# A change to a kernel

A Trainium2 kernel in Tile for eight cores. Each change is traced through the code before it is run; then its result is given, and at the end why.

## The inputs

From the reference program:

~~~python
kernel_name = 'mk_xattn_ffn_d1_seqx_r4_c7e211'
~~~

The reference program's inputs, by name, type and shape, before any split over the cores:

~~~text
x: bfloat16 [4, 512, 1024]
ctx_4096: bfloat16 [4, 64, 1024]
L0_xattn_Wq: bfloat16 [1536, 1024]
L0_xattn_Wk: bfloat16 [384, 1024]
L0_xattn_Wv: bfloat16 [384, 1024]
L0_xattn_Wo: bfloat16 [1024, 1536]
L0_ffn_w_gate: bfloat16 [2752, 1024]
L0_ffn_w_up: bfloat16 [2752, 1024]
L0_ffn_w_down: bfloat16 [1024, 2752]
~~~

## The kernel

This version passes the check below.

~~~python
from contextlib import ExitStack
from concourse import mybir, bass
from concourse.masks import make_identity
from concourse.libnrt import PhysicalAddress, get_dma_mask_from_physical, logical_to_physical_core_id
BF = mybir.dt.bfloat16
F32 = mybir.dt.float32
I8 = mybir.dt.int8
ALU = mybir.AluOpType
AF = mybir.ActivationFunctionType
X = mybir.AxisListType.X
POOL = mybir.EngineType.Pool
SCALE = 96.0 ** -0.5
GROUPS = [list(range(8))]
def input_shard_spec():
    eight = ("core_a", "core_b", "hbm")
    return {
        "x": (("core_a", "core_b"), None, None),
        "ctx_4096": (("core_a", "core_b"), None, None),
        "L0_xattn_Wq": ("hbm", None),
        "L0_xattn_Wk": ("hbm", None),
        "L0_xattn_Wv": ("hbm", None),
        "L0_xattn_Wo": (eight, None),
        "L0_ffn_w_gate": (eight, None),
        "L0_ffn_w_up": (eight, None),
        "L0_ffn_w_down": (eight, None),
    }
def kernel(tc, ins, outs):
    nc = tc.nc
    out = outs[0]
    x, ctx = ins["x"], ins["ctx_4096"]
    Wq, Wk, Wv, Wo = (ins["L0_xattn_" + n] for n in ("Wq", "Wk", "Wv", "Wo"))
    Wg, Wu, Wd = (ins["L0_ffn_w_" + n] for n in ("gate", "up", "down"))
    V, S, G, T = nc.vector, nc.scalar, nc.gpsimd, nc.tensor
    es = ExitStack()
    P0 = es.enter_context(tc.sbuf_pool(name="p0", bufs=1))
    idt = P0.tile([128, 128], BF, name="idt")
    make_identity(nc, idt[:])
    half = P0.tile([128, 1], F32, name="half")
    G.memset(half[:], -0.5)
    gu_all = [P0.tile([128, 8, 8, 344], BF, name="gu_all%d" % i) for i in range(2)]
    x1 = [P0.tile([128, 1024], F32, name="x1_%d" % c) for c in range(2)]
    xqT = [P0.tile([128, 8, 128], BF, name="xqT%d" % c) for c in range(2)]
    sx = [P0.tile([128, 1], F32, name="sx%d" % c) for c in range(2)]
    wsend = [P0.tile([128, 2752], BF, name="ws%d" % i) for i in range(2)]
    dsend = P0.tile([128, 22, 128], BF, name="dsend")
    def ln_sums(pool, src):
        st = pool.tile([128, 12], F32, name="bnst", bufs=3)
        V.bn_stats(st[:, 0:6], src[:, 0:512])
        V.bn_stats(st[:, 6:12], src[:, 512:1024])
        return st
    def ln_stats(pool, st):
        mv = pool.tile([128, 4], F32, name="bnmv", bufs=4)
        V.bn_aggr(mv[:, 0:2], st[:])
        V.tensor_scalar(mv[:, 2:3], mv[:, 1:2], 1e-5, None, ALU.add)
        G.tensor_tensor(mv[:, 3:4], mv[:, 2:3], half[:], ALU.pow)
        return mv
    def ln_norm(mv, src, dst):
        V.tensor_scalar(dst, src, mv[:, 0:1], mv[:, 3:4], ALU.subtract, ALU.mult)
    def absmax_scale(pool, am, s):
        n = s.shape[0]
        inv = pool.tile([128, 1], F32, name="inv", bufs=4)
        V.tensor_scalar(s, am, 1.0 / 127.0, 1e-8, ALU.mult, ALU.max)
        V.reciprocal(inv[0:n, :], s)
        return inv[0:n, :]
    def copy(eng, dst, src):
        if eng == "s":
            S.copy(dst, src)
        else:
            V.tensor_copy(dst, src)
    ae = ExitStack()
    A = ae.enter_context(tc.sbuf_pool(name="att", bufs=1))
    wo_all = A.tile([128, 8, 12, 128], BF, name="wo_all")
    aorecv = [A.tile([128, 1536], BF, name="aorecv%d" % c) for c in range(2)]
    wosend = A.tile([128, 12, 128], BF, name="wosend")
    qT = A.tile([128, 8, 512], BF, name="qT")
    kT = A.tile([128, 2, 576], BF, name="kT")
    v = A.tile([128, 4, 2, 98], BF, name="v")
    vc = A.tile([128, 2, 2, 98], BF, name="vc")
    kTc = A.tile([128, 2, 2, 128], BF, name="kTc")
    ones = A.tile([128, 128], BF, name="ones")
    aq = A.tile([128, 8], F32, name="aq")
    ak = A.tile([128, 2], F32, name="ak")
    xo = A.tile([128, 2, 1024], BF, name="xo")
    ee = ExitStack()
    e2 = ExitStack()
    E2 = e2.enter_context(tc.sbuf_pool(name="early2", bufs=1, side="right"))
    L1 = e2.enter_context(tc.sbuf_pool(name="loop", bufs=1, side="right"))
    E = ee.enter_context(tc.sbuf_pool(name="early", bufs=1, side="right"))
    aos = L1.tile([128, 3072], BF, name="aos")
    aosend = [aos[:, q * 768:(q + 1) * 768] for q in range(4)]
    atb = [L1.tile([128, 1024], BF, name="at%d" % i) for i in range(3)]
    nmz = [L1.tile([128, 4, 97], BF, name="nmz%d" % i) for i in range(2)]
    pe1 = ExitStack()
    PE1 = pe1.enter_context(tc.psum_pool(name="ps1", bufs=1))
    pid = nc.sync.partition_id()
    G.memset(vc[:], 0.0)
    G.memset(vc[0:64, 0, :, 96:97], 1.0)
    G.memset(vc[64:128, 1, :, 96:97], 1.0)
    G.memset(v[:, :, :, 96:97], 1.0)
    G.memset(ones[:], 1.0)
    G.memset(kTc[:], 0.0)
    for e in range(2):
        G.memset(kTc[96:97, :, e, 64 * e:64 * e + 64], 1.0)
    G.memset(kT[96:97], 1.0)
    G.memset(dsend[:, 21, :], 0.0)
    V.memset(qT[96:97], 0.0)
    scratch = gu_all[1][:].rearrange("p r k o -> p (r k o)")
    def slot(i):
        return scratch[:, i * 1024:(i + 1) * 1024]
    def load(a, *parts):
        for (r0, n, w, src) in parts:
            nc.sync.dma_start(out=a[r0:r0 + n, 0:w], in_=src)
        return a
    def bank():
        return PE1.tile([128, 512], F32, name="bk", bufs=8)
    def transpose_blocks(mk, src, rows, dst, ncol=8, evict="s"):
        t = mk()[:].bitcast(BF).rearrange("p (k r) -> p k r", k=8)
        for k in range(ncol):
            T.transpose(t[:, k, 0:rows], src[0:rows, k * 128:(k + 1) * 128], idt[0:rows, 0:rows])
        if dst is not None:
            copy(evict, dst, t[:, 0:ncol, 0:rows])
    xnT = E.tile([128, 8, 640], BF, name="xnT")
    wkT = aos[:, 0:1536].rearrange("p (k r) -> p k r", k=8)
    wvT = aos[:, 1536:3072].rearrange("p (k r) -> p k r", k=8)
    xt, wkv, wq = {}, {}, {}
    def load_x(t):
        xt[t] = load(slot(t), (0, 128, 1024, x[0, t * 128:(t + 1) * 128, :]))
    def load_kv(i, g):
        wkv[2 * i + g] = load(slot(5 + 2 * i + g), (0, 96, 1024, (Wk, Wv)[i][g * 96:(g + 1) * 96, :]))
    def load_q(i):
        g, j = i // 3, i % 3
        r0 = (4 * g + 3) * 96 + 32 * j
        wq[i] = load(slot(9 + i), (0, 96, 1024, Wq[(4 * g + j) * 96:(4 * g + j + 1) * 96, :]), (96, 32, 1024, Wq[r0:r0 + 32, :]))
    gu_nat = [[scratch[:, 16896 + t * 1024:17920 + t * 1024] for t in range(3)],
              [scratch[:, 19968:20992]] + [t[:] for t in atb[1:]]]
    dn_nat = E2.tile([128, 2752], BF, name="dn")
    wo_nat = scratch[:, 15360:16896]
    def load_gu(wi, t):
        load(gu_nat[wi][t], (0, 128 if t < 2 else 88, 1024, (Wg, Wu)[wi][t * 128:min(344, t * 128 + 128), :]))
    load_x(0)
    load_kv(0, 0)
    load_x(1)
    load_kv(0, 1)
    load_x(2)
    load_q(0)
    load_x(3)
    load_q(1)
    cx = load(slot(4), (0, 64, 1024, ctx[0]), (64, 64, 1024, ctx[0]))
    load_gu(0, 0)
    load_gu(0, 1)
    load_kv(1, 0)
    load_gu(0, 2)
    load_kv(1, 1)
    load(wo_nat, (0, 128, 1536, Wo[:, :]))
    load_q(2)
    load_gu(1, 0)
    load_q(3)
    load_gu(1, 1)
    load_gu(1, 2)
    load_q(4)
    load_q(5)
    load(dn_nat, (0, 128, 2752, Wd[:, :]))
    for c in range(2):
        nc.sync.dma_start(out=xo[:, c, :], in_=x[0, bass.ds((pid % 2) * 128 + c * 256, 128), :])
    def x_trans(t):
        transpose_blocks(bank, xt[t], 128, xnT[:, :, t * 128:(t + 1) * 128], evict="ssvv"[t])
    def prep_kv(i, wT, ev, gs=(0, 1)):
        for g in gs:
            transpose_blocks(bank, wkv[2 * i + g], 96, wT[:, :, g * 96:(g + 1) * 96], evict=ev)
    wqT = {}
    wq_store = [xqT[0][:], xqT[1][:], x1[0][:].bitcast(BF)[:, 0:1024].rearrange("p (k r) -> p k r", k=8),
                x1[1][:].bitcast(BF)[:, 0:1024].rearrange("p (k r) -> p k r", k=8)]
    def wq_trans(i):
        wqT[i] = wq_store[i % 4]
        transpose_blocks(bank, wq[i], 128, wqT[i], evict="s")
    qps = {}
    def q_proj(i, mk=None, ks=(0, 8), evict=True):
        g, j = i // 3, i % 3
        if ks[0] == 0:
            qps[i] = (mk or bank)()
        ps = qps[i]
        for k in range(*ks):
            T.matmul(ps[:], lhsT=wqT[i][:, k, :], rhs=xnT[:, k, 0:512], start=k == 0, stop=k == 7)
        if ks[1] == 8 and evict:
            q_evict(i)
    def q_evict(i):
        g, j, ps = i // 3, i % 3, qps[i]
        V.tensor_scalar(qT[32 * j:32 * j + 32, 4 * g + 3, :], ps[96:128, :], SCALE, None, ALU.mult)
        S.activation(qT[0:96, 4 * g + j, :], ps[0:96, :], AF.Copy, scale=SCALE)
        for hd in ((4 * g + j,) if j < 2 else (4 * g + 3, 4 * g + 2)):
            absmax(aq[0:96, hd:hd + 1], qT[0:96, hd, :])
    def absmax(dst, src):
        V.tensor_reduce(out=dst, in_=src, axis=X, op=ALU.max, apply_absolute_value=True)
    psc = []
    def k_proj(g):
        if g == 0:
            psc.append(bank())
        ps = bank()
        lt = [wkT[:, k, g * 96:g * 96 + 96] for k in range(8)]
        for k in range(8):
            T.matmul(ps[0:96, :], lhsT=lt[k], rhs=xnT[:, k, 0:512], start=k == 0, stop=k == 7)
        for k in range(8):
            T.matmul(psc[0][0:96, g * 64:g * 64 + 64], lhsT=lt[k], rhs=xnT[:, k, 512:576], start=k == 0, stop=k == 7)
        V.tensor_copy(kT[0:96, g, 0:512], ps[0:96, :])
        if g == 1:
            kc = psc[0][0:96, 0:128].rearrange("p (g n) -> p g n", g=2)
            V.tensor_copy(kT[0:96, :, 512:576], kc)
            for e in range(2):
                S.copy(kTc[0:96, :, e, 64 * e:64 * e + 64], kc)
            for h in range(2):
                absmax(ak[0:96, h:h + 1], kT[0:96, h, :])
    def v_proj(t):
        ps = bank()
        for k in range(8):
            T.matmul(ps[:, 0:192], lhsT=xnT[:, k, t * 128:(t + 1) * 128], rhs=wvT[:, k, :], start=k == 0, stop=k == 7)
        pv = ps[:, 0:192].rearrange("p (g d) -> p g d", g=2)
        if t < 4:
            S.copy(v[:, t, :, 0:96], pv)
        else:
            S.copy(vc[0:64, 0, :, 0:96], pv[0:64])
            S.copy(vc[64:128, 1, :, 0:96], pv[64:128])
    def scales(a, rows, widths):
        am = E.tile([128, 4], F32, name="wam", bufs=4)
        for i, (t, w) in enumerate(zip(a, widths)):
            V.tensor_reduce(out=am[0:rows, i:i + 1], in_=t[0:rows, 0:w], axis=X, op=ALU.max, apply_absolute_value=True)
        if len(a) > 1:
            V.tensor_reduce(out=am[0:rows, 3:4], in_=am[0:rows, 0:len(a)], axis=X, op=ALU.max)
        m = am[0:rows, 3:4] if len(a) > 1 else am[0:rows, 0:1]
        s = am[0:rows, 3:4]
        return s, absmax_scale(E, m, s)
    def requant(a, rows, n, s, inv, eng, qeng=None):
        i8 = E2.tile([128, 1024], I8, name="wi8", bufs=2)
        if qeng is None:
            S.activation(i8[0:rows, 0:n], a[0:rows, 0:n], AF.Copy, scale=inv)
        else:
            qeng.tensor_scalar(i8[0:rows, 0:n], a[0:rows, 0:n], inv, None, ALU.mult)
        dq = E2.tile([128, 1024], BF, name="wdq", bufs=4)
        eng.tensor_scalar(dq[0:rows, 0:n], i8[0:rows, 0:n], s, None, ALU.mult)
        return dq
    dqs = {}
    gus = {}
    def scale_gu(wi, t):
        rows = 128 if t < 2 else 88
        gus[wi, t] = scales([gu_nat[wi][t]], rows, [1024])
    def quant_gu(wi, t):
        rows = 128 if t < 2 else 88
        a = gu_nat[wi][t]
        s, inv = gus[wi, t] if (wi, t) in gus else scales([a], rows, [1024])
        dqs[wi, t] = requant(a, rows, 1024, s, inv, V)
    def trans_gu_evict(wi, t, ps, ev):
        rows = 128 if t < 2 else 88
        snd = wsend[wi][:].rearrange("p (k r) -> p k r", k=8)
        copy(ev, snd[:, :, t * 128:t * 128 + rows], ps[:].bitcast(BF).rearrange("p (k r) -> p k r", k=8)[:, :, 0:rows])
    def trans_gu(wi, t, mk=None, ev=None):
        rows = 128 if t < 2 else 88
        snd = wsend[wi][:].rearrange("p (k r) -> p k r", k=8)
        transpose_blocks(mk or bank, dqs[wi, t], rows, snd[:, :, t * 128:t * 128 + rows], evict=ev or "svv"[t])
    def trans_wo_a():
        transpose_blocks(bank, wo_nat[:, 0:1024], 128, wosend[:, 0:8, :], evict="s")
    def trans_wo_b():
        transpose_blocks(bank, wo_nat[:, 1024:1536], 128, wosend[:, 8:12, :], ncol=4)
    dn = [dn_nat[:, c0:c0 + w] for (c0, w) in ((0, 1024), (1024, 1024), (2048, 704))]
    dns = []
    dnam = []
    def max_dn(i):
        if i == 0:
            dnam.append(L1.tile([128, 4], F32, name="wam"))
        absmax(dnam[0][:, i:i + 1], dn[i])
        if i == 2:
            s = dnam[0][:, 3:4]
            V.tensor_reduce(out=s, in_=dnam[0][:, 0:3], axis=X, op=ALU.max)
            dns.extend((s, absmax_scale(L1, s, s)))
    def quant_dn(i):
        w = dn[i].shape[1]
        dqs["d", i] = requant(dn[i], 128, w, dns[0], dns[1], V, V)
    def trans_dn(i, mk, eng="s"):
        dq = dqs["d", i]
        t = mk[:, 0:512].bitcast(BF).rearrange("p (k r) -> p k r", k=8)
        nb = dn[i].shape[1] // 128
        for k in range(nb):
            T.transpose(t[:, k, :], dq[:, k * 128:(k + 1) * 128], idt[:])
        if i == 2:
            T.transpose(t[0:64, nb, :], dq[:, 640:704], idt[:])
        copy(eng, dsend[:, 8 * i:8 * i + nb, :], t[:, 0:nb, :])
        if i == 2:
            S.copy(dsend[0:64, 21, :], t[0:64, nb, :])
    def bound(ps):
        pr = L1.tile([128, 8], BF, name="pr")
        m = L1.tile([128, 1], F32, name="bound")
        flag = L1.tile([128, 1], mybir.dt.int32, name="flag")
        for g in range(2):
            V.tensor_scalar(pr[0:96, 4 * g:4 * g + 4], aq[0:96, 4 * g:4 * g + 4], ak[0:96, g:g + 1], None, ALU.mult)
        T.matmul(ps[:, 0:8], lhsT=ones[0:96, :], rhs=pr[0:96, :], start=True, stop=True)
        V.tensor_reduce(out=m[:], in_=ps[:, 0:8], axis=X, op=ALU.max)
        V.tensor_scalar(flag[:], m[:], 64.0, None, ALU.is_le)
        return flag
    PE_, DVE_, ACT_ = mybir.EngineType.PE, mybir.EngineType.DVE, mybir.EngineType.Activation
    def guard(flag, ps):
        bounded = nc.values_load(flag[0:1, 0:1], engines=[PE_, DVE_])
        with tc.If(bounded == 0, preferred_fallthrough_block=False):
            for nm in nmz:
                V.memset(nm[:], 0.0)
            for hd in range(8):
                g, nm = hd // 4, nmz[hd % 2]
                for q in range(4):
                    lt = qT[0:96, hd, q * 128:(q + 1) * 128]
                    part = L1.tile([128, 2], F32, name="part", bufs=2)
                    for i, ks in enumerate((slice(0, 512), slice(512, 576))):
                        w = ks.stop - ks.start
                        T.matmul(ps[:, 0:w], lhsT=lt, rhs=kT[0:96, g, ks], start=True, stop=True)
                        V.tensor_reduce(out=part[:, i:i + 1], in_=ps[:, 0:w], axis=X, op=ALU.max)
                    V.tensor_reduce(out=nm[:, q, 96:97], in_=part[:], axis=X, op=ALU.max, negate=True)
                for q in range(4):
                    T.matmul(ps[0:97, q * 128:(q + 1) * 128], lhsT=nm[:, q, :], rhs=idt[:], start=True, stop=True)
                V.tensor_copy(qT[96:97, hd, :], ps[96:97, :])
    with tc.manual_schedule(engines={PE_, DVE_, POOL}):
        mv = [None] * 4
        for t in range(4):
            st = ln_sums(E, xt[t])
            mv[t] = ln_stats(E, st)
            if t < 2:
                nb = E.tile([128, 1], F32, name="nb", bufs=2)
                G.tensor_scalar(nb[:], mv[t][:, 0:1], mv[t][:, 3:4], -1.0, ALU.mult, ALU.mult)
                S.activation(xt[t], xt[t], AF.Identity, scale=mv[t][:, 3:4], bias=nb[:])
            if t == 0:
                prep_kv(0, wkT, "s")
            if t == 3:
                ln_norm(mv[2], xt[2], xt[2])
        ln_norm(mv[3], xt[3], xt[3])
        x_trans(0)
        wq_trans(0)
        for t in range(1, 4):
            x_trans(t)
        transpose_blocks(bank, cx, 128, xnT[:, :, 512:640], evict="s")
        wq_trans(1)
        scale_gu(0, 0)
        scale_gu(0, 1)
        scale_gu(0, 2)
    region = tc.manual_schedule(engines={PE_, POOL})
    region.__enter__()
    quant_gu(0, 0)
    quant_gu(0, 1)
    k_proj(0)
    quant_gu(0, 2)
    prep_kv(1, wvT, "s")
    k_proj(1)
    wq_trans(2)
    q_proj(0)
    trans_gu(0, 0)
    trans_gu(0, 1)
    wq_trans(3)
    quant_gu(1, 0)
    q_proj(1)
    trans_gu(0, 2)
    with tc.collective(replica_groups=GROUPS, shared_outs=[gu_all[0][:]], sems=1, stream="gate") as c1:
        inc = c1.remote_dma_broadcast_einops(
            gu_all[0][:].rearrange("p r k o -> p r (k o)"), wsend[0][:], remote_sem=c1.sems[0], repeat="R p f -> S p R f")
        c1.wait_inc(c1.sems[0], inc, acquire=[gu_all[0][:]])
    quant_gu(1, 1)
    wq_trans(4)
    q_proj(2)
    quant_gu(1, 2)
    wq_trans(5)
    q_proj(3)
    q_proj(4)
    region.__exit__(None, None, None)
    ordered = tc.manual_schedule(engines={PE_, POOL, DVE_, ACT_})
    ordered.__enter__()
    q_proj(5)
    for t in range(4):
        v_proj(t)
    trans_wo_a()
    trans_wo_b()
    v_proj(4)
    flag = bound(bank())
    late = []
    for t in range(2):
        late.append(bank())
        transpose_blocks(lambda: late[t], dqs[1, t], (128, 128, 88)[t], None)
    guard(flag, bank())
    for t in range(2):
        trans_gu_evict(1, t, late[t], "v")
    cc_cm = tc.collective(
        replica_groups=GROUPS,
        shared_outs=[wo_all[:], gu_all[1][:], aorecv[0][:], aorecv[1][:]], sems=5)
    cc = cc_cm.__enter__()
    i_wo = cc.remote_dma_broadcast_einops(
        wo_all[:].rearrange("p r k o -> p r (k o)"), wosend[:].rearrange("p k o -> p (k o)"),
        remote_sem=cc.sems[0], repeat="R p f -> S p R f")
    cc.wait_inc(cc.sems[0], i_wo, acquire=[wo_all[:]])
    def bcast_up(hf):
        ks = slice(4 * hf, 4 * hf + 4)
        inc = cc.remote_dma_broadcast_einops(
            gu_all[1][:, :, ks, :].rearrange("p r k o -> p r (k o)"), wsend[1][:, 1376 * hf:1376 * hf + 1376],
            remote_sem=cc.sems[1 + hf], repeat="R p f -> S p R f")
        cc.wait_inc(cc.sems[1 + hf], inc, acquire=[gu_all[1][:, :, ks, :]])
    pe1.close()
    pse = ExitStack()
    PS = pse.enter_context(tc.psum_pool(name="ps2", bufs=1, reuse_waits="tile"))
    sT = [PS.tile([128, 1024], F32, name="sT0")]
    cps = PS.tile([128, 512], F32, name="cps")
    mps = [PS.tile([128, 512], F32, name="mp%d" % i) for i in range(2)][::-1]
    pv3 = [mps[0], PS.tile([128, 512], F32, name="pv"), mps[1]]
    sT.append(PS.tile([128, 1024], F32, name="sT1"))
    heads = [(c, g, j) for c in range(2) for g in range(2) for j in range(4)]
    at, atc = {}, {}
    def scores(t):
        c, g, j = heads[t]
        for b in range(4):
            T.matmul(sT[t % 2][:, b * 256:(b + 1) * 256], lhsT=kT[0:97, g, b * 128:(b + 1) * 128],
                     rhs=qT[0:97, 4 * g + j, c * 256:(c + 1) * 256], start=True, stop=True)
    def exps(t):
        at[t] = atb[t % 3][:].rearrange("p (b n) -> p b n", b=4)
        S.activation(atb[t % 3][:], sT[t % 2][:], AF.Exp)
    def scores_ctx(u):
        c, g, _ = heads[4 * u]
        for j in range(4):
            T.matmul(cps[:, (j // 2) * 256:(j // 2) * 256 + 256], lhsT=kTc[0:97, g, j % 2, :],
                     rhs=qT[0:97, 4 * g + j, c * 256:(c + 1) * 256], start=j % 2 == 0, stop=j % 2 == 1)
    def exps_ctx(u):
        atc[u] = E2.tile([128, 2, 256], BF, name="atc", bufs=2)
        S.activation(atc[u][:].rearrange("p b n -> p (b n)"), cps[:], AF.Exp)
    def pvs(t):
        c, g, j = heads[t]
        for q in range(2):
            o, qs = pv3[(t // 4 * 2 + q) % 3][:, 98 * j:98 * j + 97], slice(q * 128, (q + 1) * 128)
            for b in range(4):
                T.matmul(o, lhsT=at[t][:, b, qs], rhs=v[:, b, g, 0:97], start=b == 0, stop=False)
            T.matmul(o, lhsT=atc[t // 4][:, j // 2, qs], rhs=vc[:, j % 2, g, 0:97], start=False, stop=True)
    def norm(u):
        c, g, _ = heads[4 * u]
        for q in range(2):
            po = pv3[(2 * u + q) % 3][:, 0:392].rearrange("p (h d) -> p h d", h=4)
            rc = L1.tile([128, 4, 1], F32, name="rc", bufs=2)
            V.reciprocal(rc[:], po[:, :, 96:97])
            V.tensor_tensor(aosend[2 * c + q][:, g * 384:g * 384 + 384].rearrange("p (h d) -> p h d", h=4), po[:, :, 0:96],
                            rc[:].to_broadcast([128, 4, 96]), ALU.mult)
    def exchange(c):
        for arm in tc.SwitchCoreId([POOL], n=256):
            r = arm.logical % 8
            h = r % 2
            for tgt, par in ((r ^ 1, 1 - h), (r, h)):
                phys = logical_to_physical_core_id(arm.logical - r + tgt, arm.node_id_4, trn_type="TRN2")
                pa = PhysicalAddress.from_phys(phys, node_id=arm.node_id_4)
                cc.remote_dma(aorecv[c][:, 768 * h:768 * h + 768], aosend[2 * c + par], remote_sem=cc.sems[3 + c],
                              pid=pa.pnc, routing_id=pa.rid,
                              dma_engine_mask=get_dma_mask_from_physical(arm.pa.phys, phys))
        cc.wait_inc(cc.sems[3 + c], 32, acquire=[aorecv[c][:]])
    aoT = {}
    def ao_trans(c, c0, nb, mk, eng):
        if c0 == 0:
            aoT[c] = L.tile([128, 12, 128], BF, name="aoT", bufs=2)
        transpose_blocks(lambda: mk[:, 0:512], aorecv[c][:, c0 * 128:(c0 + nb) * 128], 128, aoT[c][:, c0:c0 + nb, :], ncol=nb, evict=eng)
    def wo_half(c, hf, ps, ks=(0, 12)):
        hs = slice(hf * 512, (hf + 1) * 512)
        for kk in range(*ks):
            T.matmul(ps[:, 0:512], lhsT=aoT[c][:, kk, :], rhs=wo_all[:, 4 * hf:4 * hf + 4, kk, :],
                     start=kk == 0, stop=kk == 11)
        if ks[1] == 12 and c == 0:
            residual(c, hf, ps)
    st2 = {}
    def residual(c, hf, ps):
        hs = slice(hf * 512, (hf + 1) * 512)
        V.tensor_tensor(x1[c][:, hs], ps[:, 0:512], xo[:, c, hs], ALU.add)
    def stats(c, hf):
        hs = slice(hf * 512, (hf + 1) * 512)
        if hf == 0:
            st2[c] = L.tile([128, 12], F32, name="bnst", bufs=2)
        V.bn_stats(st2[c][:, hf * 6:hf * 6 + 6], x1[c][:, hs])
    xq = {}
    def ln2(c):
        xc = L.tile([128, 1024], F32, name="xc", bufs=1)
        mv = L.tile([128, 4], F32, name="bnmv", bufs=2)
        V.bn_aggr(mv[:, 0:2], st2[c][:])
        V.tensor_scalar(mv[:, 2:3], mv[:, 1:2], 1e-5, None, ALU.add)
        G.tensor_tensor(mv[:, 3:4], mv[:, 2:3], half[:], ALU.pow)
        ln_norm(mv, x1[c][:], xc[:])
        am = L.tile([128, 1], F32, name="xam", bufs=2)
        V.tensor_reduce(out=am[:], in_=xc[:], axis=X, op=ALU.max, apply_absolute_value=True)
        inv = absmax_scale(L, am[:], sx[c][:])
        i8 = E2.tile([128, 1024], I8, name="wi8", bufs=2)
        xq[c] = wsend[c][:, 0:1024]
        for hs in (slice(0, 512), slice(512, 1024)):
            S.activation(i8[:, hs], xc[:, hs], AF.Copy, scale=inv)
            V.tensor_copy(xq[c][:, hs], i8[:, hs])
    def xq_trans(c, mk):
        transpose_blocks(mk, xq[c], 128, xqT[c][:], evict="v")
    def xq_trans_half(c, hf, mk):
        transpose_blocks(lambda: mk[:, 0:512], xq[c][:, hf * 512:(hf + 1) * 512], 128, xqT[c][:, 4 * hf:4 * hf + 4, :], ncol=4, evict="v")
    le = ExitStack()
    n = len(heads)
    scores(0)
    exps(0)
    scores(1)
    scores_ctx(0)
    exps_ctx(0)
    max_dn(0)
    max_dn(1)
    ee.close()
    L = le.enter_context(tc.sbuf_pool(name="late", bufs=1, side="right", reuse_waits="tile"))
    fill = {0: lambda: max_dn(2), 1: lambda: quant_dn(0), 4: lambda: quant_dn(1), 8: lambda: trans_dn(0, cps, "v"), 9: lambda: trans_dn(1, cps, "v"),
            5: lambda: quant_dn(2), 13: lambda: ao_trans(0, 0, 8, cps, "v"), 14: lambda: ao_trans(0, 8, 4, mps[1], "v")}
    for t in range(n):
        u = t // 4
        if t + 1 < n:
            exps(t + 1)
        if t % 4 == 3 and u < 3:
            exps_ctx(u + 1)
        if t + 2 < n:
            scores(t + 2)
        pvs(t)
        if t == 0:
            trans_gu(1, 2, lambda: mps[1])
        if t % 4 == 2 and u < 3:
            scores_ctx(u + 1)
        if t % 4 == 3:
            norm(u)
        if t in fill:
            fill[t]()
        if t == 7:
            exchange(0)
            bcast_up(0)
    exchange(1)
    bcast_up(1)
    warm = L.tile([128, 1], F32, name="warm")
    S.activation(warm[:], half[:], AF.Silu)
    wo_half(0, 0, mps[1])
    stats(0, 0)
    wo_half(0, 1, sT[0])
    ao_trans(1, 0, 4, mps[0], "s")
    ao_trans(1, 4, 4, mps[1], "s")
    stats(0, 1)
    trans_dn(2, cps)
    wo_half(1, 0, sT[1], (0, 4))
    ao_trans(1, 8, 4, mps[0], "s")
    wo_half(1, 0, sT[1], (4, 12))
    wo_half(1, 1, pv3[1], (0, 8))
    ln2(0)
    xq_trans_half(0, 0, mps[0])
    wo_half(1, 1, pv3[1], (8, 10))
    xq_trans_half(0, 1, mps[1])
    wo_half(1, 1, pv3[1], (10, 12))
    for hf, ps in enumerate((sT[1], pv3[1])):
        residual(1, hf, ps)
        stats(1, hf)
    ln2(1)
    ordered.__exit__(None, None, None)
    cc_cm.__exit__(None, None, None)
    le.close()
    e2.close()
    pse.close()
    ae.close()
    F = es.enter_context(tc.sbuf_pool(name="ffn", bufs=1, reuse_waits="tile"))
    PF = es.enter_context(tc.psum_pool(name="ps3", bufs=1, reuse_waits="tile"))
    down_all = F.tile([128, 8, 22, 128], BF, name="down_all")
    with tc.collective(replica_groups=GROUPS, shared_outs=[down_all[:]], sems=1) as c2:
        inc = c2.remote_dma_broadcast_einops(
            down_all[:].rearrange("p r k o -> p r (k o)"), dsend[:].rearrange("p k o -> p (k o)"),
            remote_sem=c2.sems[0], repeat="R p f -> S p R f")
        c2.wait_inc(c2.sems[0], inc, acquire=[down_all[:]])
    hq = {}
    def mm_tile():
        return PF.tile([128, 512], F32, name="mm", bufs=2)
    def gate_up(c, extra=None):
        h = F.tile([128, 2752], F32, name="h", bufs=2)
        hm = F.tile([128, 8], F32, name="hm", bufs=2)
        for R in range(8):
            if extra and R in extra:
                extra[R]()
            ps = PF.tile([128, 1024], F32, name="gu", bufs=3)
            for wi in range(2):
                for k in range(8):
                    T.matmul(ps[:, wi * 512:wi * 512 + 344], lhsT=xqT[c][:, k, :], rhs=gu_all[wi][:, R, k, :],
                             start=k == 0, stop=k == 7)
            sil = F.tile([128, 344], F32, name="sil", bufs=2)
            S.activation(sil[:], ps[:, 0:344], AF.Silu, scale=sx[c][:])
            hs = h[:, R * 344:(R + 1) * 344]
            V.scalar_tensor_tensor(hs, ps[:, 512:856], sx[c][:], sil[:], ALU.mult, ALU.mult)
            V.tensor_reduce(out=hm[:, R:R + 1], in_=hs, axis=X, op=ALU.max, apply_absolute_value=True)
        am = F.tile([128, 1], F32, name="ham", bufs=2)
        sh = F.tile([128, 1], F32, name="sh", bufs=2)
        V.tensor_reduce(out=am[:], in_=hm[:], axis=X, op=ALU.max)
        inv = absmax_scale(F, am[:], sh[:])
        q = F.tile([128, 2816], BF, name="hq", bufs=1)
        G.memset(q[:, 2752:2816], 0.0)
        for (c0, w) in ((0, 1024), (1024, 1024), (2048, 704)):
            i8 = F.tile([128, 1024], I8, name="hi8", bufs=2)
            S.activation(i8[:, 0:w], h[:, c0:c0 + w], AF.Copy, scale=inv)
            V.tensor_copy(q[:, c0:c0 + w], i8[:, 0:w])
        hq[c] = (q, sh)
    hqTs = {}
    def hq_trans(c, parts):
        q = hq[c][0]
        if 0 in parts:
            hqTs[c] = F.tile([128, 22, 128], BF, name="hqT", bufs=2)
        hqT = hqTs[c]
        for i in parts:
            c0, nb = ((0, 8), (8, 8), (16, 6))[i]
            transpose_blocks(mm_tile, q[:, c0 * 128:(c0 + nb) * 128], 128, hqT[:, c0:c0 + nb, :], ncol=nb, evict="vsv"[i])
    def down(c, widths, done, extra=None):
        hqT, sh = hqTs[c], hq[c][1]
        y = F.tile([128, 1024], BF, name="y", bufs=2)
        c0 = 0
        for p, w in enumerate(widths):
            hs = slice(c0, c0 + w)
            ps = PF.tile([128, 512], F32, name="gu", bufs=3)
            for k in range(22):
                if extra and p == 1 and k in extra:
                    extra[k]()
                T.matmul(ps[:, 0:w], lhsT=hqT[:, k, :], rhs=down_all[:, c0 // 128:(c0 + w) // 128, k, :],
                         start=k == 0, stop=k == 21)
            V.scalar_tensor_tensor(y[:, hs], ps[:, 0:w], sh[:], x1[c][:, hs], ALU.mult, ALU.add)
            done(y, hs)
            c0 += w
    with tc.manual_schedule(engines={mybir.EngineType.PE}):
        gate_up(0, {6: lambda: xq_trans(1, mm_tile)})
        gate_up(1, {6: lambda: hq_trans(0, (0, 1)), 7: lambda: hq_trans(0, (2,))})
    fin = gu_all[0][:].rearrange("p r k o -> p (r k o)")[:, 0:16384].rearrange("p (c r d) -> p c r d", c=2, r=8)
    with tc.collective(replica_groups=GROUPS, shared_outs=[fin], sems=7) as c3:
        def send(c, sem):
            def f(y, hs):
                sm = sem.pop(0)
                for arm in tc.SwitchCoreId([POOL], n=256):
                    r = arm.logical % 8
                    phys = logical_to_physical_core_id(arm.logical - r, arm.node_id_4, trn_type="TRN2")
                    pa = PhysicalAddress.from_phys(phys, node_id=arm.node_id_4)
                    full = get_dma_mask_from_physical(arm.pa.phys, phys)
                    bits = [e for e in range(16) if full >> e & 1][:8]
                    c3.remote_dma(fin[:, c, r, hs], y[:, hs], remote_sem=sm, pid=pa.pnc, routing_id=pa.rid,
                                  dma_engine_mask=sum(1 << e for e in bits))
                    if r == 0:
                        c3.wait_inc(sm, 64, acquire=[fin[:, c, :, hs]])
                for par in range(2):
                    dst = out.rearrange("b (t p) d -> p t b d", p=128)[:, 2 * c + par, :, hs]
                    eng = nc.scalar if par and c and hs.stop == 1024 else nc.sync
                    eng.dma_start(out=dst, in_=fin[:, c, par:8:2, hs])
            return f
        with tc.manual_schedule(engines={mybir.EngineType.PE}):
            down(0, (512, 512), send(0, list(c3.sems[0:2])), {14: lambda: hq_trans(1, (0, 1)), 20: lambda: hq_trans(1, (2,))})
            down(1, (256, 256, 256, 128, 128), send(1, list(c3.sems[2:7])))
    es.close()
~~~

## The check

Each version is built for the chip and then run in the instruction-level simulator with its race detector on. The run must end, and the outputs must be finite and agree with the reference within bounds. A version can fail by a data race, a semaphore race, a deadlock, NaN or inf, wrong values, a read of memory that it has not written, or a refusal by the build. The simulator fills memory that was never written with NaN and refuses most reads of bytes that still belong to an earlier tile. Tile gives a tile its slot at its first write; tiles of one tag take their slots in the order in which the code first writes them, while other ready work may be reordered; a deadlock over slots is found when the kernel is built.

## Change 1, to the kernel above

~~~diff
--- before.py
+++ after.py
@@ -16,9 +16,9 @@
     return {
         "x": (("core_a", "core_b"), None, None),
         "ctx_4096": (("core_a", "core_b"), None, None),
-        "L0_xattn_Wq": ("hbm", None),
+        "L0_xattn_Wq": ("hbm", ("core_a", "core_b")),
         "L0_xattn_Wk": ("hbm", None),
-        "L0_xattn_Wv": ("hbm", None),
+        "L0_xattn_Wv": ("hbm", ("core_a", "core_b")),
         "L0_xattn_Wo": (eight, None),
         "L0_ffn_w_gate": (eight, None),
         "L0_ffn_w_up": (eight, None),
@@ -121,16 +121,22 @@
             copy(evict, dst, t[:, 0:ncol, 0:rows])
     xnT = E.tile([128, 8, 640], BF, name="xnT")
     wkT = aos[:, 0:1536].rearrange("p (k r) -> p k r", k=8)
-    wvT = aos[:, 1536:3072].rearrange("p (k r) -> p k r", k=8)
-    xt, wkv, wq = {}, {}, {}
+    nat = x1[0][:].bitcast(BF)
+    wqn, wvn = (nat[:, a:a + 256 * m].rearrange("p (i c) -> p i c", i=m) for a, m in ((0, 6), (1536, 2)))
+    wsnd = [x1[1][:].bitcast(BF)[:, a:a + 2 * w].rearrange("p (b r) -> p b r", b=2) for a, w in ((0, 512), (1024, 448))]
+    wrcv = [scratch[:, a:a + 8 * w].rearrange("p (k r) -> p k r", k=8) for a, w in ((7168, 512), (11264, 448))]
+    wvT = wrcv[1][:, :, 256:448]
+    wqT = [wrcv[i // 4][:, :, (i % 4) * 128:(i % 4) * 128 + 128] for i in range(6)]
+    xt, wkv = {}, {}
     def load_x(t):
         xt[t] = load(slot(t), (0, 128, 1024, x[0, t * 128:(t + 1) * 128, :]))
-    def load_kv(i, g):
-        wkv[2 * i + g] = load(slot(5 + 2 * i + g), (0, 96, 1024, (Wk, Wv)[i][g * 96:(g + 1) * 96, :]))
-    def load_q(i):
-        g, j = i // 3, i % 3
-        r0 = (4 * g + 3) * 96 + 32 * j
-        wq[i] = load(slot(9 + i), (0, 96, 1024, Wq[(4 * g + j) * 96:(4 * g + j + 1) * 96, :]), (96, 32, 1024, Wq[r0:r0 + 32, :]))
+    def load_k(g):
+        wkv[g] = load(slot(5 + g), (0, 96, 1024, Wk[g * 96:(g + 1) * 96, :]))
+    def load_qv():
+        for g in range(2):
+            r = g * 384
+            nc.sync.dma_start(out=wqn[0:96, 3 * g:3 * g + 3, :], in_=Wq[r:r + 288, :].rearrange("(j p) c -> p j c", p=96))
+            nc.sync.dma_start(out=wqn[96:128, 3 * g:3 * g + 3, :], in_=Wq[r + 288:r + 384, :].rearrange("(j p) c -> p j c", p=32))
     gu_nat = [[scratch[:, 16896 + t * 1024:17920 + t * 1024] for t in range(3)],
               [scratch[:, 19968:20992]] + [t[:] for t in atb[1:]]]
     dn_nat = E2.tile([128, 2752], BF, name="dn")
@@ -138,41 +144,51 @@
     def load_gu(wi, t):
         load(gu_nat[wi][t], (0, 128 if t < 2 else 88, 1024, (Wg, Wu)[wi][t * 128:min(344, t * 128 + 128), :]))
     load_x(0)
-    load_kv(0, 0)
+    load_k(0)
     load_x(1)
-    load_kv(0, 1)
     load_x(2)
-    load_q(0)
+    load_qv()
+    load_k(1)
     load_x(3)
-    load_q(1)
+    nc.sync.dma_start(out=wvn[0:96], in_=Wv[:, :].rearrange("(g p) c -> p g c", p=96))
     cx = load(slot(4), (0, 64, 1024, ctx[0]), (64, 64, 1024, ctx[0]))
-    load_gu(0, 0)
-    load_gu(0, 1)
-    load_kv(1, 0)
-    load_gu(0, 2)
-    load_kv(1, 1)
+    for t in range(3):
+        load_gu(0, t)
     load(wo_nat, (0, 128, 1536, Wo[:, :]))
-    load_q(2)
-    load_gu(1, 0)
-    load_q(3)
-    load_gu(1, 1)
-    load_gu(1, 2)
-    load_q(4)
-    load_q(5)
+    for t in range(3):
+        load_gu(1, t)
     load(dn_nat, (0, 128, 2752, Wd[:, :]))
     for c in range(2):
         nc.sync.dma_start(out=xo[:, c, :], in_=x[0, bass.ds((pid % 2) * 128 + c * 256, 128), :])
     def x_trans(t):
         transpose_blocks(bank, xt[t], 128, xnT[:, :, t * 128:(t + 1) * 128], evict="ssvv"[t])
-    def prep_kv(i, wT, ev, gs=(0, 1)):
-        for g in gs:
-            transpose_blocks(bank, wkv[2 * i + g], 96, wT[:, :, g * 96:(g + 1) * 96], evict=ev)
-    wqT = {}
-    wq_store = [xqT[0][:], xqT[1][:], x1[0][:].bitcast(BF)[:, 0:1024].rearrange("p (k r) -> p k r", k=8),
-                x1[1][:].bitcast(BF)[:, 0:1024].rearrange("p (k r) -> p k r", k=8)]
-    def wq_trans(i):
-        wqT[i] = wq_store[i % 4]
-        transpose_blocks(bank, wq[i], 128, wqT[i], evict="s")
+    def prep_k(g):
+        transpose_blocks(bank, wkv[g], 96, wkT[:, :, g * 96:(g + 1) * 96], evict="s")
+    def prep_q():
+        t = bank()[:].bitcast(BF).rearrange("p (b i r) -> p b i r", b=2, i=4)
+        for b in range(2):
+            for i in range(4):
+                T.transpose(t[:, b, i, :], wqn[:, i, b * 128:(b + 1) * 128], idt[:])
+        S.copy(wsnd[0], t.rearrange("p b i r -> p b (i r)"))
+    def prep_qv():
+        t = bank()[:].bitcast(BF).rearrange("p (b r) -> p b r", b=2)
+        for b in range(2):
+            cs = slice(b * 128, (b + 1) * 128)
+            for i in range(2):
+                T.transpose(t[:, b, i * 128:(i + 1) * 128], wqn[:, 4 + i, cs], idt[:])
+            for g in range(2):
+                T.transpose(t[:, b, 256 + g * 96:352 + g * 96], wvn[0:96, g, cs], idt[0:96, 0:96])
+        S.copy(wsnd[1], t[:, :, 0:448])
+    def share(i):
+        for arm in tc.SwitchCoreId([POOL], n=256):
+            r = arm.logical % 8
+            for tgt in range(r % 2, 8, 2):
+                phys = logical_to_physical_core_id(arm.logical - r + tgt, arm.node_id_4, trn_type="TRN2")
+                pa = PhysicalAddress.from_phys(phys, node_id=arm.node_id_4)
+                c0.remote_dma(wrcv[i][:, 2 * (r // 2):2 * (r // 2) + 2, :], wsnd[i], remote_sem=c0.sems[i],
+                              pid=pa.pnc, routing_id=pa.rid,
+                              dma_engine_mask=get_dma_mask_from_physical(arm.pa.phys, phys))
+        c0.wait_inc(c0.sems[i], 64, acquire=[wrcv[i]])
     qps = {}
     def q_proj(i, mk=None, ks=(0, 8), evict=True):
         g, j = i // 3, i % 3
@@ -294,6 +310,8 @@
         V.tensor_reduce(out=m[:], in_=ps[:, 0:8], axis=X, op=ALU.max)
         V.tensor_scalar(flag[:], m[:], 64.0, None, ALU.is_le)
         return flag
+    c0_cm = tc.collective(replica_groups=GROUPS, shared_outs=wrcv, sems=2, stream="qv")
+    c0 = c0_cm.__enter__()
     PE_, DVE_, ACT_ = mybir.EngineType.PE, mybir.EngineType.DVE, mybir.EngineType.Activation
     def guard(flag, ps):
         bounded = nc.values_load(flag[0:1, 0:1], engines=[PE_, DVE_])
@@ -323,16 +341,18 @@
                 G.tensor_scalar(nb[:], mv[t][:, 0:1], mv[t][:, 3:4], -1.0, ALU.mult, ALU.mult)
                 S.activation(xt[t], xt[t], AF.Identity, scale=mv[t][:, 3:4], bias=nb[:])
             if t == 0:
-                prep_kv(0, wkT, "s")
+                prep_k(0)
             if t == 3:
                 ln_norm(mv[2], xt[2], xt[2])
         ln_norm(mv[3], xt[3], xt[3])
         x_trans(0)
-        wq_trans(0)
-        for t in range(1, 4):
-            x_trans(t)
+        prep_q()
+        x_trans(1)
+        prep_k(1)
+        x_trans(2)
+        x_trans(3)
         transpose_blocks(bank, cx, 128, xnT[:, :, 512:640], evict="s")
-        wq_trans(1)
+        prep_qv()
         scale_gu(0, 0)
         scale_gu(0, 1)
         scale_gu(0, 2)
@@ -342,13 +362,13 @@
     quant_gu(0, 1)
     k_proj(0)
     quant_gu(0, 2)
-    prep_kv(1, wvT, "s")
+    share(0)
+    share(1)
+    c0_cm.__exit__(None, None, None)
     k_proj(1)
-    wq_trans(2)
     q_proj(0)
     trans_gu(0, 0)
     trans_gu(0, 1)
-    wq_trans(3)
     quant_gu(1, 0)
     q_proj(1)
     trans_gu(0, 2)
@@ -357,10 +377,8 @@
             gu_all[0][:].rearrange("p r k o -> p r (k o)"), wsend[0][:], remote_sem=c1.sems[0], repeat="R p f -> S p R f")
         c1.wait_inc(c1.sems[0], inc, acquire=[gu_all[0][:]])
     quant_gu(1, 1)
-    wq_trans(4)
     q_proj(2)
     quant_gu(1, 2)
-    wq_trans(5)
     q_proj(3)
     q_proj(4)
     region.__exit__(None, None, None)
~~~

### Trace

1. The hunks in order.
   - Spec: `Wq` and `Wv` gain a column split over `("core_a", "core_b")`.
   - Views: `wqn`/`wvn` lie in `x1[0]`, `wsnd` in `x1[1]`, and `wrcv`, `wvT`, `wqT` in `scratch` (`gu_all[1]`).
   - Loads: `load_k` and `load_qv` replace `load_kv` and `load_q`.
   - Preparation: `prep_k`, `prep_q`, `prep_qv` use banks of tag `bk`, and `share` uses `c0.sems[0..1]`.
   - Collective `c0`, stream "qv", opens before the first scheduled region and closes in the second.
   - Calls: the `wq_trans` and `prep_kv` calls go, and the shares come between `quant_gu(0, 2)` and `k_proj(1)`.

2. Shapes of the shards. `("hbm", None)` gave `Wq` 768 local rows (`r` up to 384 + 384) by 1024. The pair axes number four, since eight cores over (a, b, hbm) leave 2·2·2, so the local block is now 768 x 256. `Wv` is 192 x 256. In `wqn` the size is 6·256 = 1536, then `wvn` takes 1536:2048; `x1[0]` as bf16 holds 2048. `wsnd` covers 0:1024 and 1024:1920 of 2048. Everything fits.

3. Does `wrcv` meet a live slot? `wrcv[0]` is 7168:11264 and `wrcv[1]` is 11264:14848. `slot(5)` and `slot(6)` end at 7168. `wo_nat` starts at 15360, `gu_nat[0]` at 16896, and `gu_nat[1][0]` ends at 20992 of 22016. Nothing local writes 7168:14848 before the peers do, so an early arrival spoils nothing.

4. Row order of Q. Before, tile i = 3g+j held head 4g+j on partitions 0:96 and rows (4g+3)·96+32j on 96:128. Now, for g=1, `r = 384`: `Wq[384:672]` with p=96 gives heads 4, 5, 6 to i=3, 4, 5, and `Wq[672:768]` with p=32 gives the thirds of head 7. This is the same order. For V, rows g·96+p go to `wvn[0:96, g]`; partitions 96:128 are never written, and the only read is `wvn[0:96, g, cs]`.

5. The transposes. `prep_q` fills b=0..1, i=0..3 of one bank: 1024 bf16, 2048 bytes, exactly a bank. `prep_qv` puts i=4 and 5 at 0:256 and V at 256:352 and 352:448, with b=1 starting at 512. Every run is even and word aligned, so the pair rule the Trainium skill gives for 2-byte transposes moves nothing. `t[:, :, 0:448]` reads only written columns. ScalarE reads PSUM and writes SBUF, which is legal. Each transpose clears only status bits, and no accumulation shares the bank.

6. Is the column order right at the receiver? Local block b of core r holds global columns 256·(r//2)+128b, thus k = 2·(r//2)+b, provided the split follows a-major order. Core r's batch and its position in `out` use the same order: `fin[:, c, par:8:2, hs]` maps r//2 to b. Destination `wrcv[i][:, 2 * (r // 2):2 * (r // 2) + 2, :]` is k = 0,1 for r=0, 2,3 for r=3, and 6,7 for r=7. Targets `range(r % 2, 8, 2)` keep the hbm half: r=3 sends to 1, 3, 5, 7. Each core gets four blocks, and all eight k are filled.

7. Consumers. `wqT[3]` is `wrcv[0][:, :, 384:512]`, `wqT[4]` is `wrcv[1][:, :, 0:128]`, and `wvT` is 256:448. `q_proj` reads `wqT[i][:, k, :]`, 128 adjacent columns, and `v_proj` reads 192. K still uses `wkT` in `aos`, filled by `prep_k(0)` and `prep_k(1)` before `k_proj`. `wq`, `wq_store` and `prep_kv` have no remaining user. The name `c0` reused in `down` and `gate_up` is local there, and in the `dn` list it belongs to the comprehension.

8. Does the count 64 come up? Each core receives four transfers per semaphore. In `exchange`, two transfers with the full mask meet 32, so 16 each for self and r^1. In `send`, eight transfers of eight engines meet 64, so the count follows the engines in the mask. For `share`, 4·16 = 64 requires a full mask of 16 for r to r+2, r+4, r+6 as well. The passing `send` uses only `[e for e in range(16) if full >> e & 1][:8]`, which proves at least eight engines to core 0 from each core and does not prove sixteen. The body of `get_dma_mask_from_physical` is not printed. A narrower mask for distant cores would leave the wait short and every core stuck at `q_proj(0)`. This remains open.

9. Could the sharing deadlock by order? On Pool: the pow and `nb` work, then `share(0)`, `share(1)`, then c1's broadcast. `share` needs `wsnd`, produced by ScalarE from `prep_q` and `prep_qv`, whose transposes precede `k_proj(0)` on TensorE. No sender needs a received block before sending. TensorE meets the received data first at `q_proj(0)`. There is no cycle in the printed order.

10. Bank tag `bk`, 8 slots. `psc[0]` stays live from `k_proj(0)` through the kc reads after `k_proj(1)`. In between come only `psc`, two `ps` tiles and the earlier evictions; the removed `prep_kv(1)` took two more. Every other tile up to `k_proj(1)` has an eviction depending only on its own transposes, so the turn-over there cannot lock.

11. Reuse of the sources and the landing area. `residual(0)` writes `x1[0]` after the transposes read it. `residual(1)` writes `x1[1]`, the source of `share`, far later; the write-after-read edge on the DMA is Tile's to add. `wrcv` lies in `gu_all[1]`, and `cc` names `gu_all[1][:]` in `shared_outs` and opens after `v_proj(4)`, the last reader of `wvT`. A peer's `bcast_up` must therefore await this core's readiness for those bytes.

12. Scope. `c0` opens outside a region and closes inside one; `cc` already opens inside `ordered` and closes outside, though that crossing is the other way. Whether the builder objects to this shape is not shown. Three-dimensional operands of `remote_dma` are contiguous on both sides (1024 or 896 elements per partition), and the shapes match.

13. Weighing. Layout, row order, written bytes and order of issue all close. The riskiest new access is the peers' write into `wrcv`, closed by `c0.wait_inc(c0.sems[i], 64, acquire=[wrcv[i]])` before `q_proj(0)`. What stays open is the engine count behind 64 for distant pairs, whose failure would be a hang; the collective's crossing of regions is second. Neither is shown by a printed line, so a pass is forecast.

Verdict before the run: it passes the check (chance of passing: 69 in 100).

### Result

The version deadlocked.

~~~text
concourse.bass_interp.DeadlockException: Deadlock detected!
 Core 2 deadlocked waiting for Sem101 (collective_0_88), sem=48 is_ge 64 in instruction I-15803
 Core 2 deadlocked waiting for Sem122 (DMAHOSTGEN1_88), sem=48 is_ge 96 in instruction I-18182
 Core 4 deadlocked 
~~~

## Trying a fix

Step 8 found it: `Sem101 (collective_0_88)` on core 2 stops at 48, short of `share`'s 64. Likely two senders' masks hold 8 engines: 16+16+8+8. Sem122's 48 of 96 likely follows; the message is cut at core 4. Capping at 8 engines, as `send` does, makes 32.

~~~diff
--- before.py
+++ after.py
@@ -186,8 +186,10 @@
                 phys = logical_to_physical_core_id(arm.logical - r + tgt, arm.node_id_4, trn_type="TRN2")
                 pa = PhysicalAddress.from_phys(phys, node_id=arm.node_id_4)
+                full = get_dma_mask_from_physical(arm.pa.phys, phys)
+                bits = [e for e in range(16) if full >> e & 1][:8]
                 c0.remote_dma(wrcv[i][:, 2 * (r // 2):2 * (r // 2) + 2, :], wsnd[i], remote_sem=c0.sems[i],
                               pid=pa.pnc, routing_id=pa.rid,
-                              dma_engine_mask=get_dma_mask_from_physical(arm.pa.phys, phys))
-        c0.wait_inc(c0.sems[i], 64, acquire=[wrcv[i]])
+                              dma_engine_mask=sum(1 << e for e in bits))
+        c0.wait_inc(c0.sems[i], 32, acquire=[wrcv[i]])
     qps = {}
     def q_proj(i, mk=None, ks=(0, 8), evict=True):
~~~

Each core receives four transfers per semaphore; eight engines each give exactly 32, whichever full mask a pair has, provided it holds at least eight. `send` shows that only toward core 0. No buffer, order or byte changes. The remaining risk is a fault that the hang hid: a race of the `wrcv` writes against other uses of `gu_all[1]`, or a column order that differs from step 6. A pass is more likely than not. Chance of passing: 79 in 100.

The patched version passed the check.

The pass bears out step 8's arithmetic. A capped mask gives at most 8, so four senders reach 32 only if every same-parity pair's mask holds at least eight engines. The split 16+16+8+8 and the link to Sem122 stay guesses at lines not printed. The patch cures the hang, was not run on a chip, and gives up the engines beyond eight per send. `exchange` needs no mending: its 32 is met.

## Why change 1 failed

The rule comes from the printed code: a `remote_dma` raises the receiver's semaphore once per engine in its mask, so an announced count must equal the sum of the mask widths of the sends that it stands for. In `send`, eight senders trimmed to eight engines meet 64. `wait_inc` itself holds no engine; later accesses of `wrcv[i]` wait, and no later event supplies what is missing. Before the change each core loaded all of its `Wq` and `Wv` rows itself, so neither `q_proj` nor `v_proj` read bytes that stood behind a remote count.

The masks are fixed when the program is built, so a chip would also hang if it counts like this (not run); the Trainium skill says of hangs that unsatisfiable semaphore waits are a usual cause.

The trace in hindsight. Step 8 computed the need correctly ("4·16 = 64 requires a full mask of 16 for r to r+2, r+4, r+6 as well") but left it open, and step 13 then named `c0.wait_inc(c0.sems[i], 64, acquire=[wrcv[i]])` as the line that closes the riskiest access. That count, paired with the untrimmed mask, is the fault.

The printed code argued against the full mask: `exchange` trusts it only for self and `r ^ 1`, while `send`, which crosses to core 0 from all cores, trims `full` with `[:8]` before it counts 64. That trim marks eight as the width relied on, so an untrimmed 16 needed evidence, and a forecast of 69 in 100 gave the open point too little weight.

Step 9 finds no cycle, but a short count deadlocks without one. The crossing of regions in step 12 remains in the patched version, which passes.

To carry over. When a remote send with an untrimmed engine mask is extended to new core pairs, add up the mask widths of all senders against the announced count; where other code trims the mask before counting, treat 16 per sender as unproven.
